# A change to a kernel

A Trainium2 kernel in raw Bass. Each change is traced through the code before it is run; then its result is given, and at the end why.

## The inputs

From the reference program:

~~~python
kernel_name = 'mk_xattn_ffn_d2_seqx_r4_3f2755'
~~~

The reference program's inputs, by name, type and shape:

~~~text
x: float32 [16, 128, 512]
ctx_2048: float32 [16, 128, 512]
L0_xattn_w_in: float32 [384, 128]
L0_xattn_b_in: float32 [384]
L0_xattn_w_out: float32 [128, 128]
L0_xattn_b_out: float32 [128]
L0_xattn_w_ct: float32 [128, 128]
L0_xattn_b_ct: float32 [128]
L0_ffn_weight1: bfloat16 [1408, 512]
L0_ffn_weight2: bfloat16 [1408, 512]
L0_ffn_weight3: bfloat16 [512, 1408]
L1_xattn_wq: float32 [512, 512]
L1_xattn_bq: float32 [512]
L1_xattn_wkv: float32 [1024, 512]
L1_xattn_bkv: float32 [1024]
L1_xattn_wp: float32 [512, 512]
L1_xattn_bp: float32 [512]
L1_ffn_gate_w: float32 [32, 512]
L1_ffn_bias: float32 [32]
L1_ffn_w_gate: float32 [32, 256, 512]
L1_ffn_w_up: float32 [32, 256, 512]
L1_ffn_w_down: float32 [32, 512, 256]
L1_ffn_sg: float32 [256, 512]
L1_ffn_su: float32 [256, 512]
L1_ffn_sd: float32 [512, 256]
~~~

## The kernel

This version passes the check below. Parts that the changes do not touch are left out, as marked.

~~~python
import math
from contextlib import ExitStack
import concourse.bass as bass
from concourse import mybir
ALU = mybir.AluOpType
ACT = mybir.ActivationFunctionType
AX = mybir.AxisListType
F32 = mybir.dt.float32
F16 = mybir.dt.float16
BF16 = mybir.dt.bfloat16
U32 = mybir.dt.uint32
P = 128
NB, S, D = 16, 128, 512
EPS = 1e-5
H0, D0 = 8, 16
H1, D1 = 16, 32
BAND = 64
WIN = P + 2 * BAND
QT = D // P
# ... lines 20 to 24 left out
WCOL = 3 * FF * D // P
# ... lines 26 to 31 left out
NE, TOPK = 32, 6
# ... lines 33 to 43 left out
def between(step):
    return step + 2.0 ** (math.frexp(step)[1] - 9)
# ... lines 46 to 49 left out
def phase_layer0_attention(nc, T, I):
    ctx = ExitStack()
    sb = lambda n, s, d: ctx.enter_context(nc.sbuf_tensor(n, s, d))
    T["used"] = []
    dma_sem = lambda n: T["ctx"].enter_context(nc.semaphore(n))
    def sem(n):
        T["used"].append(ctx.enter_context(nc.semaphore(n)))
        return T["used"][-1]
    x, wn = T["x"], T["wn"]
    ident, identb = T["ident"], T["identb"]
    X_AT = [0, 2, 4, 8, 12, NB]
    DVE_ROWS = 4
    NSUM = NB - DVE_ROWS
    w_in = sb("w_in", [P, 3, P], F32)
    w_out = sb("w_out", [P, P], F32)
    w_ct = sb("w_ct", [P, P], F32)
    bias = sb("bias0", [P, 5], F32)
    bv_row = sb("bv_row", [P, P], F32)
    mask = sb("band_mask", [P, 2, WIN], BF16)
    stats = sb("stats", [P, NB, 6], F32)
    mv = sb("mv", [P, NB, 2], F32)
    std = sb("std", [P, NB, 1], F32)
    rstd = sb("rstd", [P, NB, 1], F32)
    xn = sb("xn", [P, 2, D], F32)
    parts = sb("qk_parts", [P, 2, 3, D], BF16)
    resid = sb("qk_resid", [P, 2, D], F32)
    qst = sb("q_stack", [P, 2, H0, D], BF16)
    kst = sb("k_stack", [P, 2, H0, D], BF16)
# ... lines 78 to 84 stand in the diff
    ot = sb("o_t", [P, D], F32)
    ro = sb("relu_o", [P, D], F32)
    ctx_sb = sb("ctx_tile", [P, 2, D], F32)
    yy = sb("gated", [P, D], F32)
    sc1 = sb("absmax", [P, NBLK], BF16)
    rsc1 = sb("absmax_recip", [P, NBLK], F32)
    rep = sb("block_scale", [P, NBLK], BF16)
    sca = sb("sc_blocks", [SBP, 3, 2, BLK], BF16)
    scf = sb("sc_work", [SBP, 3, 2, BLK], F32)
    sums = sb("sc_sums", [P, 3], F32)
    mean = sb("sc_mean", [P, 3], BF16)
    am = sb("sc_am", [SBP, 3, 2], F32)
    qf = sb("sc_qf", [SBP, 3, 2], BF16)
    rqf = sb("sc_rqf", [SBP, 3, 2], F32)
    scb = sb("sc_bf", [SBP, 3, 2, BLK], BF16)
    lvl = sb("nf4_scaled", [P, 2, CH], BF16)
    above = sb("nf4_above", [P, 2, NLV, CH], F16)
    ident16 = sb("ident_f16", [P, P], F16)
    half16 = sb("nf4_half_step", [P, NLV - NDV, P], F16)
# ... lines 104 to 110 left out
    masked = sb("masked_scores", [P, 2, 2, WIN], BF16)
    ones = T["ones"]
    M = [ctx.enter_context(nc.psum_tensor(f"ps_max{k}", [P, 2, WIN], F32)) for k in range(2)]
    SP = [ctx.enter_context(nc.psum_tensor(f"ps_sc{k}", [P, 2, WIN], F32)) for k in range(2)]
# ... lines 115 to 119 left out
    dr_sc = nc.dram_tensor("dr_sc", [3, MBLK], BF16).ap()
    dr_rep = nc.dram_tensor("dr_rep", [3, MBLK], BF16).ap()
    s_w, s_wo, s_wn = dma_sem("a_weights"), dma_sem("a_weights_out"), [dma_sem(f"a_nf4_in{m}") for m in range(3)]
    s_x = [dma_sem(f"a_xin{k}") for k in range(len(X_AT) - 1)]
    s_scw, s_scr, s_repw, s_repr = (dma_sem(n) for n in ("a_sc_wr", "a_sc_rd", "a_rep_wr", "a_rep_rd"))
    s_pw = [[dma_sem(f"a_parts_wr{k}{g}") for g in range(2)] for k in range(2)]
    s_ld = [dma_sem("a_stack_g0"), dma_sem("a_stack_g1")]
    s_mw, s_mw0, s_mr0 = dma_sem("a_max_wr"), dma_sem("a_first_max_wr"), dma_sem("a_first_max_rd")
    s_mr = [dma_sem("a_max_rd0"), dma_sem("a_max_rd1")]
    s_ctx = [dma_sem("a_ctx0"), dma_sem("a_ctx1")]
    s_c, s_cx, s_ko, s_sc = sem("a_const"), sem("a_const_pool"), sem("a_k_ones"), sem("a_sc")
    s_st, s_mv, s_std, s_rstd = sem("a_bn"), sem("a_mv"), sem("a_std"), sem("a_rstd")
    s_sum, s_nf = sem("a_sc_sum"), sem("a_nf4")
    s_abs, s_fold, s_am = sem("a_nf4_magnitudes"), sem("a_nf4_fold"), sem("a_block_max")
    s_rs1, s_rs2 = sem("a_row_sum"), sem("a_square_sum")
    s_sg, s_cut, s_nmr = sem("a_nf4_sign"), sem("a_nf4_sign_at"), sem("a_neg_mean_rstd")
    s_i16, s_lv, s_ab, s_lm, s_nw = sem("a_ident_f16"), sem("a_nf4_scaled"), sem("a_nf4_above"), sem("a_nf4_mm"), sem("a_nf4_done")
    s_xn, s_proj, s_p1, s_res, s_p2, s_p3 = (sem(n) for n in
        ("a_xn", "a_proj", "a_part1", "a_resid", "a_part2", "a_part3"))
# ... lines 139 to 144 stand in the diff
    def ge(e, s, v):
        if not isinstance(v, int) or v > 0:
            e.wait_ge(s, v)
    def batches(e, body):
        for b in range(2):
            body(0, b, b, b == 0, False, False)
        with nc.Fori(1, NB // 2 - 1, engines=[e.engine], hint_back_edge=True) as j:
            for b in range(2):
                body(j, 2 * j + b, b, False, False, False)
        for b in range(2):
            body(NB // 2 - 1, NB - 2 + b, b, False, True, b == 1)
    def kept(kp):
        return (BAND, 2 * WIN) if kp == 0 else (0, 2 * WIN - BAND)
    def chunk_cols(qt):
        lo, hi = max(0, qt * P - BAND), min(D, qt * P + P + BAND)
        return lo, hi, lo - (qt * P - BAND)
    blocks = [(0, 8), (1, 8), (2, 22)]
    PRODUCTS = [(qst, 0, [(0, 0, 2), (2, 0, 3), (5, 0, 1)]), (kst, 1, [(0, 0, 3), (3, 0, 1), (4, 0, 2)])]
    NF_INC = 5
# ... lines 164 to 171 left out
    MNB = MBLK // P
    PIECES = [(m, lo, lo + MNB // 2, fold[:]) for m in (1, 2) for lo in (0, MNB // 2)]
    def load_x(e, k):
        lo, hi = X_AT[k:k + 2]
        e.dma_start(x[:, lo:hi, :], I["x"][lo:hi].rearrange("b s d -> s b d")).then_inc(s_x[k], 16)
    with nc.Block() as block:
        @block.sync
        def _(sp):
# ... lines 180 to 203 left out
            def max_back(b, g, u):
                sp.wait_ge(s_mw, 16 * u)
                sp.dma_start(qst[96:98, b, 4 * g:4 * g + 4, :],
# ... lines 207 to 211 left out
            def body(j, i, b, first, last, final):
                max_out(b, 1, 2 * i + 1)
                max_back(b, 1, 2 * i + 1)
                ge(sp, s_y, i - 1)
                sp.dma_start(ctx_sb[:, b, :], I["ctx"][bass.ds(i, 1), :, :].rearrange("o p d -> p (o d)")).then_inc(s_ctx[b], 16)
                if not last:
                    write_parts(i + 2, b)
                if not final:
                    max_out(1 - b, 0, 2 * i + 2)
                if not last:
                    sp.wait_ge(s_s, 16 * i + 8)
                    load_stack(i + 2, b, 0, 8 * (i - b) + 32)
                if not final:
                    max_back(1 - b, 0, 2 * i + 2)
                if not last:
                    sp.wait_ge(s_s, 16 * i + 16)
                    load_stack(i + 2, b, 1, 8 * (i - b) + 32)
            batches(sp, body)
        @block.gpsimd
        def _(pool):
            for m in (ident, identb):
                pool.memset(m[:], 0.0).then_inc(s_cx, 1)
            pool.memset(mask[:], 0.0).then_inc(s_cx, 1)
            pool.wait_ge(s_cx, 3)
            for m in (ident, identb):
                pool.affine_select(out=m[:], in_=m[:], compare_op=ALU.not_equal, fill=1.0, base=0,
                                   pattern=[[-1, P]], channel_multiplier=1).then_inc(s_cx, 1)
            pool.affine_select(out=mask[:], in_=mask[:], compare_op=ALU.is_ge, fill=NEG, base=0,
                               pattern=[[0, 2], [1, WIN]], channel_multiplier=-1).then_inc(s_cx, 1)
            pool.wait_ge(s_cx, 6)
            pool.affine_select(out=mask[:], in_=mask[:], compare_op=ALU.is_ge, fill=NEG, base=2 * BAND,
                               pattern=[[0, 2], [-1, WIN]], channel_multiplier=1).then_inc(s_cx, 1)
# ... lines 244 to 248 left out
            def gather_maxima(lo, hi):
                for m, nb in blocks[lo:hi]:
                    pool.dma_start(dr_sc[m].rearrange("(t p n) -> p t n", p=P, n=nb),
                                   sc1[:, m * 88:(m + 1) * 88].rearrange("p (t n) -> p t n", n=nb)).then_inc(s_scw, 16)
                pool.wait_ge(s_scw, 16 * hi)
                pool.dma_start(sca[:, lo:hi].rearrange("p m s k -> p m (s k)"),
                               dr_sc[lo:hi].rearrange("m (p k) -> p m k", p=SBP)).then_inc(s_scr, 16)
            def spread_scales(lo, hi):
                pool.dma_start(dr_rep[lo:hi].rearrange("m (p k) -> p m k", p=SBP),
                               scb[:, lo:hi].rearrange("p m s k -> p m (s k)")).then_inc(s_repw, 16)
                pool.wait_ge(s_repw, 16 if lo == 0 else 32)
                for m, nb in blocks[lo:hi]:
                    pool.dma_start(rep[:, m * 88:(m + 1) * 88].rearrange("p (t n) -> p t n", n=nb),
                                   dr_rep[m].rearrange("(t p n) -> p t n", p=P, n=nb)).then_inc(s_repr, 16)
            pool.wait_ge(s_x[0], 16)
            load_nf(0)
            for k in range(2, len(X_AT) - 1):
                load_x(pool, k)
            pool.wait_ge(s_cx, 7)
            pool.memset(kst[96:98], 1.0).then_inc(s_ko, 1)
            pool.wait_ge(s_am, 1)
            gather_maxima(0, 1)
            pool.wait_ge(s_mp, 2)
            pool.dma_start(dr_max[0].rearrange("c a t -> a c t"), mparts[:]).then_inc(s_mw0, 16)
            pool.wait_ge(s_mw0, 16)
            pool.dma_start(qst[96:98, 0, 0:4, :], dr_max[0].rearrange("c (h q) t -> c h (q t)", h=4)).then_inc(s_mr0, 16)
# ... lines 275 to 286 stand in the diff
            act.activation(std[:, 0, :], T["eps"][:, 0:1], ACT.Sqrt).then_inc(s_std, 1)
            act.wait_ge(s_std, 1)
            def root(lo, hi):
                act.wait_ge(s_mv, hi)
                act.activation(std[:, lo:hi], mv[:, lo:hi, 1:2], ACT.Sqrt, bias=T["eps"][:, 0:1]).then_inc(s_std, 1)
            root(0, 2)
            def first_part(i, b, k):
                act.wait_ge(s_proj, 2 * i + 1 + k)
                if k == 0 and (not isinstance(i, int) or i > 0):
                    for g in range(2):
                        act.wait_ge(s_pw[1 - b][g], (8 * (i - b) + 16) if b else 8 * i)
                act.activation(parts[:, k, 0, :], G[k][:], ACT.Identity, bias=bias[:, k:k + 1]).then_inc(s_p1, 1)
            def second_part(i, k):
                act.wait_ge(s_res, 2 * i + k + 1)
                act.activation(parts[:, k, 1, :], resid[:, k, :], ACT.Copy).then_inc(s_p2, 1)
            def norm_x(i, b):
                ge(act, s_proj, 2 * i - 2)
                ge(act, s_vp, i - 1)
                act.activation(xn[:, b, :], x[:, i, :], ACT.Identity, bias=nmr[:, i, :], scale=rstd[:, i, :]).then_inc(s_xn, 1)
            def nf4_sign(m, g, k):
                if k == NDV:
                    act.wait_ge(s_lv, m + 1)
                    ge(act, s_lm, m - 1)
                act.activation(above[:, g, k, :], lvl[:, g, :], ACT.Sign, bias=cut[:, k - NDV:k - NDV + 1]).then_inc(s_sg, 1)
            def exps(u, c):
                act.wait_ge(s_s, 8 * u + c + 1)
                ge(act, s_pv, 2 * u - 1 + (c // 4))
                a, z = kept(c // 4)
                act.activation(pt[:, c, :], SP[c % 2][:].rearrange("p a w -> p (a w)")[:, a:z], ACT.Exp, scale=D0 ** -0.5).then_inc(s_e, 1)
            def o_copy(u, g):
                act.wait_ge(s_pv, 2 * u + 2)
                ge(act, s_oT, u)
                act.activation(oc[:], O[:], ACT.Copy).then_inc(s_oc, 1)
            def ot_copy(i):
                act.wait_ge(s_ob, i + 1)
                ge(act, s_op, i)
                act.activation(ot[:], G[1][:], ACT.Copy).then_inc(s_otc, 1)
            def relu(i):
                act.wait_ge(s_op, i + 1)
                ge(act, s_y, i)
                act.activation(ro[:], G[0][:], ACT.Relu, bias=bias[:, 3:4]).then_inc(s_ro, 1)
            def magnitudes(k):
                m, lo, hi, buf = PIECES[k]
                act.wait_ge(s_wn[m], 16)
                if k > 0:
                    act.wait_ge(s_am, k + 1)
                act.activation(buf, blocked(wn[:, m * MCOL:(m + 1) * MCOL])[:, lo:hi, :], ACT.Abs).then_inc(s_abs, 1)
            def row_sum(b):
                n = b - DVE_ROWS
                act.wait_ge(s_x[[k for k in range(len(X_AT) - 1) if X_AT[k] <= b][-1]], 16)
                ge(act, s_rs1, n - 1)
# ... lines 338 to 356 left out
            act.activation(negmean[:, DVE_ROWS:NB], rsum[:, DVE_ROWS:NB], ACT.Copy, scale=-1.0 / D).then_inc(s_rs1, 1)
# ... lines 358 to 361 left out
            act.activation(std[:, DVE_ROWS:NB], sqsum[:, DVE_ROWS:NB], ACT.Sqrt, scale=1.0 / D, bias=T["eps"][:, 0:1]).then_inc(s_std, 1)
            act.wait_ge(s_cut, NSG)
            act.wait_ge(s_nmr, 2)
            def body(j, i, b, first, last, final):
                if isinstance(i, int) and i == 1:
                    act.wait_ge(s_nmr, 3)
                if not last:
                    norm_x(i + 2, b)
                for c in range(8):
                    exps(2 * i, c)
                    for k in SIGN_AT[0][c]:
                        nf4_sign(2 * i, 0, k)
                    if c == 2 and not first:
                        o_copy(2 * i - 1, 1)
                    if c in (2, 6) and first:
                        magnitudes(0 if c == 2 else 1)
                    if c in (2, 3) and not last:
                        first_part(i + 2, b, c - 2)
                    if c in (4, 5) and not last:
                        second_part(i + 2, c - 4)
                for c in range(8):
                    exps(2 * i + 1, c)
                    for k in SIGN_AT[1][c]:
                        nf4_sign(2 * i + 1, 1, k)
                    if c in (2, 6) and first:
                        magnitudes(2 if c == 2 else 3)
                    if c == 1 and not first:
                        ot_copy(i - 1)
                    if c == 3:
                        o_copy(2 * i, 0)
                    if c == 4 and not first:
                        relu(i - 1)
            batches(act, body)
# ... lines 395 to 402 left out
        def _(pe):
# ... lines 404 to 410 left out
            def proj_v(i, b):
                for t in range(QT):
                    mm = pe.matmul(G[0][:, t * P:(t + 1) * P], xn[:, b, t * P:(t + 1) * P], w_in[:, 2, :], start=True, stop=True)
                mm.then_inc(s_vp, 1)
            def smax(u, b, g, c):
                hp, qt = c // QT, c % QT
                lo, hi, off = chunk_cols(qt)
                m = M[c % 2]
                ge(pe, s_mx, 8 * u + c - 1)
                for k in range(2):
                    h = 4 * g + 2 * hp + k
                    mm = pe.matmul(m[:, k, off:off + hi - lo], qst[0:96, b, h, qt * P:qt * P + P],
                                   kst[0:96, b, h, lo:hi], start=True, stop=True)
                mm.then_inc(s_smax, 1)
            def max_t(u, g):
                pe.wait_ge(s_mx, 8 * u + 8)
                pe.transpose(G[g][0:16, 0:P], mx[:, g, :], ident[:]).then_inc(s_mT, 1)
            def scores(u, b, g, c):
                kp, j = c // 4, c % 4
# ... lines 430 to 446 stand in the diff
                    kt = 2 * kp + k
                    lo, hi, off = chunk_cols(kt)
                    for j in range(4):
                        mm = pe.matmul(O[32 * j:32 * j + 32, lo:hi], va[:, b, kt, 4 * g + j, :],
                                       pt[:, 4 * kp + j, k * WIN + off - kept(kp)[0]:k * WIN + off - kept(kp)[0] + hi - lo],
                                       start=(kt == 0), stop=(kt == QT - 1), skip_group_check=True)
                mm.then_inc(s_pv, 1)
            def o_turn(u):
                pe.wait_ge(s_oc, u + 1)
                for t in range(QT):
                    mm = pe.transpose(G[0][:, t * P:(t + 1) * P], oc[:, t * P:(t + 1) * P], ident[:])
                mm.then_inc(s_oT, 1)
            def o_back(i):
                pe.wait_ge(s_on, 2 * i + 2)
                for t in range(QT):
                    mm = pe.transpose(G[1][:, t * P:(t + 1) * P], on[:, t, :], ident[:])
                mm.then_inc(s_ob, 1)
            def out_proj(i):
                pe.wait_ge(s_otc, i + 1)
                pe.wait_ge(s_on, 2 * i + 2)
                pe.matmul(G[0][:], w_out[:], ot[:], start=True, stop=True).then_inc(s_op, 1)
            def ct(i):
                pe.wait_ge(s_y, i + 1)
                pe.matmul(G[1][:], w_ct[:], yy[:], start=True, stop=True).then_inc(s_ct, 1)
            def nf4_sum(m, g, ks):
                pe.wait_ge(s_ab, NF_INC * m + NF_INC)
                if ks[0] == 0:
# ... lines 474 to 507 left out
            def body(j, i, b, first, last, final):
                for c in range(8):
                    if c == 0:
                        if not final:
                            pe.wait_ge(s_ld[0], 96 * (i + 2))
                    if not final:
# ... lines 514 to 537 left out
                    if c == 4 and not final:
# ... lines 539 to 546 left out
                    if c == 6 and not first:
                        if not final:
# ... lines 549 to 552 left out
                for c in range(8):
                    if c == 0:
                        if not final:
                            pe.wait_ge(s_ld[1], 96 * (i + 2))
                    if not final:
# ... lines 558 to 561 left out
                    if c == 1:
# ... lines 563 to 567 left out
                        if not final:
# ... lines 569 to 572 left out
                            if isinstance(i, int) and i == 1:
# ... lines 574 to 580 left out
                    if c == 3 and not first:
                        if not final:
                            pe.wait_ge(s_mp, 4 * i + 6)
                        if isinstance(i, int) and i == 1:
# ... lines 585 to 600 left out
            pe.wait_ge(s_ko, 1)
            pe.wait_ge(s_wo, 16 * 4)
            batches(pe, body)
# ... lines 604 to 614 left out
        def _(dve):
# ... lines 616 to 649 left out
            def v_copy(i, b):
                dve.wait_ge(s_vp, i + 1)
                ge(dve, s_pv, 4 * i - 4)
                dve.tensor_tensor(va[:, b, :, :, 0:D0], G[0][:].rearrange("p (t h d) -> p t h d", t=QT, d=D0),
                                  bv_row[:].rearrange("p (o h d) -> p o h d", o=1, d=D0).broadcast_to((P, QT, H0, D0)),
                                  ALU.add).then_inc(s_v, 1)
            def take_max(u, g, c):
                hp, qt = c // QT, c % QT
                lo, hi, off = chunk_cols(qt)
# ... lines 659 to 662 left out
                dve.nop(nofuse=True)
                for k in range(2):
                    at = 8 * hp + QT * k + qt
                    op = dve.tensor_tensor_reduce(masked[:, c % 2, k, off:off + hi - lo], M[c % 2][:, k, off:off + hi - lo], mask[:, k, off:off + hi - lo],
                                                  1.0, -3e38, ALU.add, ALU.max, mx[:, g, at:at + 1])
                op.then_inc(s_mx, 1)
            def max_parts(u, g):
                mt = G[g][0:16, 0:P]
                dve.wait_ge(s_mT, u + 1)
                if isinstance(u, int) and u == 1:
# ... lines 673 to 679 left out
            def o_norm(i, g):
                u = 2 * i + g
                o4 = G[0][:].rearrange("p (a w) -> p a w", w=2 * D0)
                dve.wait_ge(s_oT, u + 1)
                ge(dve, s_on, u)
                dve.reciprocal(rs[:].rearrange("p (a o) -> p a o", o=1), o4[:, :, D0:D0 + 1]).then_inc(s_rs, 1)
# ... lines 686 to 688 left out
                dve.tensor_tensor(on[:, :, 64 * g:64 * g + 64].rearrange("p t (h d) -> p t h d", d=D0),
                                  o4[:, :, 0:D0].rearrange("p (t h) d -> p t h d", t=QT),
                                  rs[:].rearrange("p (t h o) -> p t h o", t=QT, o=1).broadcast_to((P, QT, 4, D0)),
# ... lines 692 to 709 left out
            def block_max(j):
# ... lines 711 to 715 left out
                dve.tensor_reduce(sc1[:, m * MNB + lo:m * MNB + hi], buf[:, :, 0:BLK // 8], AX.X, ALU.max).then_inc(s_am, 1)
# ... lines 717 to 721 left out
            def block_recip(lo, hi):
                at = slice(lo * MNB, hi * MNB)
                dve.wait_ge(s_am, 1 if lo == 0 else 5)
                chain(dve.tensor_scalar(rsc1[:, at], sc1[:, at], TINY, None, ALU.max))
                chain(dve.reciprocal(rsc1[:, at], rsc1[:, at]))
# ... lines 727 to 732 left out
            def block_scales(lo, hi):
# ... lines 734 to 747 left out
                dve.tensor_tensor(a, a, mean_of, ALU.add).then_inc(s_sc, 1)
            dve.wait_ge(s_wn[0], 16)
            dve.tensor_reduce(sc1[:, 0:MNB], blocked(wn[:, 0:MCOL]), AX.X, ALU.max, apply_absolute_value=True).then_inc(s_am, 1)
# ... lines 751 to 778 left out
            def nf4_weight(m):
                dve.wait_ge(s_lm, m + 1)
                dve.wait_ge(s_repr, 16 if isinstance(m, int) and m < 2 else 48)
# ... lines 782 to 785 left out
            def body(j, i, b, first, last, final):
                second = isinstance(i, int) and i == 1
                for c in range(8):
                    if not final:
# ... lines 790 to 794 left out
                    if c == 5 and not final:
# ... lines 796 to 813 left out
                for c in range(8):
                    if not final:
                        take_max(2 * i + 3, 1, c)
                    if c == 2 and not final:
# ... lines 818 to 838 left out
            batches(dve, body)
# ... lines 840 to 859 left out
def attention_weights(nc, ctx, nat):
    sb = lambda n, s, d: ctx.enter_context(nc.sbuf_tensor(n, s, d))
    sem = lambda n: ctx.enter_context(nc.semaphore(n))
    return {
        "bank": ctx.enter_context(nc.psum_tensor("c_r0", [P, D], F32)),
# ... lines 865 to 867 left out
        "scale": sb("c_wscale", [P, 2, KT], F32),
# ... lines 869 to 901 left out
def round_attention_weights(dve, W, ident, part):
# ... lines 903 to 906 left out
    elif part == 2:
        dve.wait_ge(s_wi, 2)
        dve.tensor_scalar(W["scale"][:], W["absmax"][:], 1.0 / 127.0, 1e-8, ALU.mult, ALU.max).then_inc(s_wi, 1)
        dve.wait_ge(s_wi, 3)
        dve.reciprocal(W["recip"][:], W["scale"][:]).then_inc(s_wi, 1)
# ... lines 912 to 921 left out
    elif part == 7:
        for t in range(KT):
            op = dve.tensor_scalar(W["diag"][:, t, :], ident[:], W["scale"][:, 1, t:t + 1], None, ALU.mult)
        op.then_inc(W["s_wch"], 1)
    else:
        dve.tensor_scalar(W["scale"][:, 0, :], W["scale"][:, 0, :], D1 ** -0.5, None, ALU.mult).then_inc(s_wi, 1)
def phase_layer0_ffn(nc, T, I, W):
    ctx = ExitStack()
    sb = lambda n, s, d: ctx.enter_context(nc.sbuf_tensor(n, s, d))
    T["used_ffn"] = []
    def sem(n):
        T["used_ffn"].append(ctx.enter_context(nc.semaphore(n)))
        return T["used_ffn"][-1]
    x, wn, ident, identb, ones = T["x"], T["wn"], T["ident"], T["identb"], T["ones"]
# ... lines 936 to 968 left out
    def ge(e, s, val):
        if not isinstance(val, int) or val > 0:
# ... lines 971 to 1006 left out
    with nc.Block() as block:
# ... lines 1008 to 1021 left out
        def _(pe):
# ... lines 1023 to 1030 left out
            for p, (what, n, _, _) in enumerate(order):
# ... lines 1032 to 1038 left out
                for t, (col, m, f) in enumerate(banks[n]):
                    mm = pe.transpose(bank16(PS[place(p)], BF16)[:, t * P:(t + 1) * P], wn[:, col:col + P], identb[:])
# ... lines 1041 to 1069 left out
            def body(g, last):
                for ft in range(FT):
                    n = g * FT + ft
                    hidden(n, g, ft, ft % 2)
                    if ft >= 1:
                        down(n - 1, g, ft - 1, (ft - 1) % 2)
                n = g * FT + LAST
                if not last:
                    pe.wait_ge(s_h, n + FREE)
                    turn_rows(XBANK[0], g + 1, 0)
                    turn_rows(XBANK[1], g + 1, 1)
                    pe.wait_ge(s_h, n + FREE + 1)
                    turn_rows(XBANK[2], g + 1, 2)
                    turn_rows(XBANK[3], g + 1, 3)
                down(n, g, LAST, LAST % 2)
            def weight_turn(n):
                for kt in range(KT):
                    mm = pe.transpose(bank16(PS[n], BF16)[:, kt * P:(kt + 1) * P], W["int"][:, 0, n, kt * P:(kt + 1) * P], identb[:])
# ... lines 1088 to 1103 left out
        def _(act):
# ... lines 1105 to 1121 left out
            def tile(n, ft, par):
                act.wait_ge(s_ab, 2 * n + 1)
                act.wait_ge(s_h, n + (FREE if ft == 0 else 1))
                act.activation(sa[:, par, :], A[par][:], ACT.Silu, scale=1.0 / XS).then_inc(s_si, 1)
# ... lines 1126 to 1128 left out
            def body(g, last):
                for ft in range(FT):
                    tile(g * FT + ft, ft, ft % 2)
                    if ft == 4 and not last:
                        root(g + 1)
                    if ft == 4 and last:
                        act.wait_ge(W["s_mv"], 1)
                        act.activation(W["std"][:, 0:EARLY], W["mv"][:, 0:EARLY, 1:2], ACT.Sqrt, bias=T["eps"][:, 0:1]).then_inc(W["s_std"], 1)
                if not last:
                    for t in (0, 2):
                        act.wait_ge(s_xT, GT * (g + 1) + t + 1)
                        copy_rows(copy, XBANK[t], g + 1, t).then_inc(s_xTa, 1)
# ... lines 1141 to 1145 left out
        def _(dve):
# ... lines 1147 to 1152 left out
            def row_stats(gi, t):
# ... lines 1154 to 1156 left out
                dve.nop(nofuse=True)
# ... lines 1158 to 1164 left out
            def split_rows(gi, t):
                i = GT * gi + t
                if not (isinstance(gi, int) and i < 2):
# ... lines 1168 to 1212 left out
            def body(g, last):
                for ft in range(FT):
                    tile(g * FT + ft, ft, ft % 2)
                    if last:
                        if ft == 0:
                            dve.wait_ge(s_st3, EARLY)
                            for b in range(EARLY):
                                op = dve.bn_aggr(W["mv"][:, b, :], T["stats"][:, b, :])
                            op.then_inc(W["s_mv"], 1)
                        if ft == LAST:
                            dve.wait_ge(W["s_std"], 1)
                            dve.reciprocal(W["rstd"][:, 0:EARLY], W["std"][:, 0:EARLY]).then_inc(W["s_rstd"], 1)
                        if 1 <= ft <= WEIGHT_PARTS:
                            round_attention_weights(dve, W, ident, ft - 1)
                    else:
                        if ft < GT:
                            row_stats(g + 1, ft)
                        elif ft == GT + 1:
                            invert(g + 1)
                        elif ft > GT + 1 and ft < 2 * GT + 2:
                            split_rows(g + 1, ft - GT - 2)
                if not last:
                    for t in (1, 3):
                        dve.wait_ge(s_xT, GT * (g + 1) + t + 1)
                        copy_rows(dve.tensor_copy, XBANK[t], g + 1, t).then_inc(s_xTd, 1)
                dve.wait_ge(s_o, FT * g + FT + FREE)
                for t in range(GT):
                    dve.scalar_tensor_tensor(out=rows(g, t), in0=O[t][:], scalar=hinv[:, 0:1], in1=rows(g, t),
                                             op0=ALU.mult, op1=ALU.add).then_inc(s_x2, 1)
                for t in range(0 if last else GT):
                    dve.wait_ge(s_x2, GT * g + GT + t + 1)
                    dve.bn_stats(T["stats"][:, bass.ds(GT * g + t, 1), :].rearrange("p o s -> p (o s)"), rows(g, t)).then_inc(s_st3, 1)
            groups(dve, body)
    ctx.close()
def phase_layer1_attention(nc, T, I, W):
    ctx = ExitStack()
    sb = lambda n, s, d: ctx.enter_context(nc.sbuf_tensor(n, s, d))
    sem = lambda n: ctx.enter_context(nc.semaphore(n))
    x, ident, identb, ones = T["x"], T["ident"], T["identb"], T["ones"]
# ... lines 1252 to 1255 left out
    w_int, w_s, diag, wkv, bqk, bv_row, bp_row = (W[k] for k in ("int", "scale", "diag", "kv", "bqk", "bv", "bp"))
# ... lines 1257 to 1276 left out
    pt = sb("c_probs_t", [P, 2, 4 * P], F32)
# ... lines 1278 to 1296 left out
    R = [W["bank"]] + [ctx.enter_context(nc.psum_tensor(f"c_r{k}", [P, D], F32)) for k in range(1, 3)]
# ... lines 1298 to 1309 left out
    def ge(e, s, val):
        if not isinstance(val, int) or val > 0:
# ... lines 1312 to 1327 left out
    with nc.Block() as block:
# ... lines 1329 to 1337 left out
            def body(g, par, first, last):
                if not last:
                    load(g + 1, 1 - par)
# ... lines 1341 to 1367 left out
        def _(pe):
            def weight_turn(n):
                m, t = n // KT, n % KT
                pe.wait_ge(s_wc, n - len(WB) + 1)
                for kt in range(KT):
                    mm = pe.transpose(w_bank(n)[:, kt * P:(kt + 1) * P], w_int[:, m, t, kt * P:(kt + 1) * P], identb[:])
                mm.then_inc(s_wT, 1)
            def k_proj(g, par, ot):
                bank, at = k_at(ot)
# ... lines 1377 to 1384 left out
                for kt in range(KT):
                    mm = pe.matmul(bank[:, at], wkv[:, kt, ot * P:(ot + 1) * P], ct[:, par, kt, :],
# ... lines 1387 to 1399 left out
            def xq_turn(g, bb):
# ... lines 1401 to 1405 left out
                for kt in range(KT):
                    mm = pe.transpose(bank16(R[1])[:, kt * P:(kt + 1) * P], xq[:, bb, kt * P:(kt + 1) * P], identb[:])
# ... lines 1408 to 1454 left out
            def pv(par, bb, ot):
                for j in range(4):
                    mm = pe.matmul(OB[32 * j:32 * j + 32, ot * P:(ot + 1) * P], v[:, par, bb, (4 * ot + j) * DH:(4 * ot + j + 1) * DH],
                                   pt[:, ot % 2, j * P:(j + 1) * P], start=True, stop=True, skip_group_check=True)
# ... lines 1459 to 1465 left out
            def oq_turn(i):
                pe.wait_ge(s_oq, i + 1)
                for t in range(KT):
                    mm = pe.transpose(bank16(R[2])[:, t * P:(t + 1) * P], oq[:, t * P:(t + 1) * P], identb[:])
# ... lines 1470 to 1555 left out
        def _(act):
# ... lines 1557 to 1565 left out
            def k_copy(g, par, ot):
                bank, at = k_at(ot)
                act.wait_ge(s_k, 4 * g + max(ot + 1, 2))
                for j in range(4):
                    rows = slice(32 * j, 32 * j + 32)
                    op = act.activation(kbd[par][rows, ot, :, j, :],
                                        bank[rows, at].rearrange("p (b m) -> p b m", b=GB),
# ... lines 1573 to 1591 left out
            def piece(g, par, k):
# ... lines 1593 to 1598 left out
                elif k == 4:
                    xq_copy(g, 1)
                    sx_copy(g)
                    if isinstance(g, int) and g == 0:
# ... lines 1603 to 1627 left out
            def body(g, par, first, last):
                for bb in range(GB):
                    i = 2 * g + bb
                    start = first and bb == 0
                    for ot in range(KT):
                        n = 4 * i + ot
                        if ot == 1 and not start and not (first and bb == 1):
                            oq_copy(i - 2)
                        if ot == 3 and bb == 1 and not last:
                            q_bias(g + 1, 1 - par, 0)
                        act.wait_ge(s_nm, n + 1)
                        ge(act, s_T, n - 1)
                        if ot == 0:
                            ge(act, s_rs, i - 1)
                        for j in range(4):
                            op = act.activation(pr[:, ot % 2, j, :], SB[ot % 2][:, j, :], ACT.Exp, bias=nm[:, ot % 2, j:j + 1],
                                                accum_out=sm[:, bb, 4 * ot + j:4 * ot + j + 1])
                        op.then_inc(s_ex, 1)
                        if ot == 0 and bb == 0:
                            q_bias(g, par, 1)
                        if ot == 1 and not start:
                            o_copy(i - 1)
                        if not last:
                            piece(g + 1, 1 - par, 4 * bb + ot)
                        if isinstance(g, int) and g == NG - 2 and bb == 1 and ot == 3:
                            act.wait_ge(s_hm, 1)
                            act.activation(stdh[:], mvh[:, :, 1:2], ACT.Sqrt, bias=T["eps"][:, 0:1]).then_inc(s_hsd, 1)
                        if last and 4 * bb + ot >= 2:
                            for m in range(2):
                                next_copy(2 * (4 * bb + ot - 2) + m)
# ... lines 1658 to 1662 left out
        def _(dve):
# ... lines 1664 to 1715 left out
            def p_copy(n, k):
                dve.wait_ge(s_T, n + 1)
                ge(dve, s_pv, n - 1)
                dve.tensor_copy(pt[:, k % 2, :], TB[k % 2][:]).then_inc(s_pc, 1)
# ... lines 1720 to 1773 left out
            def body(g, par, first, last):
                for bb in range(GB):
                    i = 2 * g + bb
                    start = first and bb == 0
                    for ot in range(KT):
                        n = 4 * i + ot
                        if ot == 2 and not start and not (first and bb == 1):
                            out_scale(i - 2, bb)
                        take_max(n, ot)
                        if ot == 0 and bb == 0:
                            q_scale(g, 1)
                        if not last:
                            early_piece(g + 1, 1 - par, 4 * bb + ot)
                        if ot == 0 and not start and not (first and bb == 1):
                            o_round(i - 2, bb)
                        if ot >= 1:
                            p_copy(n - 1, ot - 1)
                        elif not start:
                            p_copy(n - 1, 3)
                        if ot == 2 and not start and not (first and bb == 1):
                            add_x(i - 2)
                        if isinstance(g, int) and g == NG - 2 and bb == 1 and ot == 2:
                            dve.wait_ge(s_st, HL)
                            for b in range(HL):
                                op = dve.bn_aggr(mvh[:, b, :], T["stats"][:, b, :])
                            op.then_inc(s_hm, 1)
                        if not last:
                            late_piece(g + 1, 4 * bb + ot)
                        if ot == 3 and not start:
                            o_norm(i - 1, 1 - bb)
                        if last and bb == 0 and ot == 0:
                            dve.wait_ge(s_hsd, 1)
                            dve.reciprocal(rstdh[:], stdh[:]).then_inc(s_hr, 1)
# ... lines 1807 to 1816 left out
def phase_layer1_moe(nc, T, I, out):
    ctx = ExitStack()
    sb = lambda n, s, d: ctx.enter_context(nc.sbuf_tensor(n, s, d))
    sem = lambda n: ctx.enter_context(nc.semaphore(n))
# ... lines 1821 to 1843 left out
    s_sc, s_sh, s_bk = sem("d_scatter"), sem("d_last_shared_wr"), sem("d_last_back")
    def ge(e, s, val):
        if not isinstance(val, int) or val > 0:
# ... lines 1847 to 1870 left out
    mask = sb("d_mask", [P, NB, NE], F32)
# ... lines 1872 to 1905 left out
    s_g, s_u, s_si, s_in, s_cl, s_y, s_add = (sem(n) for n in
# ... lines 1907 to 1924 left out
    def old(e):
        return not isinstance(e, int) or e >= 2
    with nc.Block() as block:
        @block.gpsimd
        def _(pool):
            pool.memset(val[:, :, NE:], UNUSED).then_inc(s_k, 1)
            pool.iota(iof[:], [[1, CAP]], base=0, channel_multiplier=0, allow_small_or_imprecise_dtypes=True).then_inc(s_k, 1)
            pool.iota(dump[:], [[S0, 2]], base=NB * P, channel_multiplier=1, allow_small_or_imprecise_dtypes=True).then_inc(s_k, 1)
# ... lines 1933 to 1935 left out
            pool.affine_select(out=tri[:], in_=oneb[:], compare_op=ALU.is_ge, fill=0.0, base=-1,
                               pattern=[[1, P]], channel_multiplier=-1).then_inc(s_k, 1)
            pool.tensor_copy(ios[:], iof[:]).then_inc(s_k, 1)
            pool.wait_ge(s_ch, SOFTPLUS + 1)
            pool.iota(vals[:, :, :, 0], [[0, NB], [0, NE]], base=0, channel_multiplier=1,
                      allow_small_or_imprecise_dtypes=True).then_inc(s_kv, 1)
            pool.iota(vals[:, :, :, 1], [[P, NB], [0, NE]], base=0, channel_multiplier=0,
# ... lines 1943 to 1949 left out
            def gather(e, buf, q):
                here = isinstance(e, int) and e < 4
                pool.wait_ge(s_lst, 5 * q + (3 if here else 5))
                if here:
                    at, at_pair = gidx[:, e:e + 1], gpair[:, e // 2:e // 2 + 1]
                else:
                    at, at_pair = gst[:, buf, 0:1], gsp[:, buf // 2, 0:1]
# ... lines 1957 to 1963 left out
                pool.nop(nofuse=True)
                pool.indirect_dma_start(xg[:, buf, :], None, h_dram,
                                        bass.IndirectOffsetOnAxis(ap=at, axis=0)).then_inc(s_gt[buf], 16)
                if buf % 2 == 0:
                    if not here:
                        pool.wait_ge(s_gpi, pair - 1)
                    pool.nop(nofuse=True)
                    pool.indirect_dma_start(xgp[:, buf // 2, :], None, h_dram,
                                            bass.IndirectOffsetOnAxis(ap=at_pair, axis=0)).then_inc(s_gp[buf // 2], 16)
            def scatter(e, par, start):
# ... lines 1974 to 1977 left out
                else:
                    pool.wait_ge(s_sc, 32 * e)
                for a in range(2):
                    pool.wait_ge(s_yo, 2 * e + a + 1)
                    pool.nop(nofuse=True)
                    pool.indirect_dma_start(out, bass.IndirectOffsetOnAxis(ap=sst[rows_of[a], par, a:a + 1], axis=0),
                                            yo[a][:, par, :], None, compute_op=ALU.add).then_inc(s_sc, 16)
# ... lines 1985 to 1988 left out
            def body(q, first, build, last):
                if build:
                    quad_vals(q + 2)
                for k in range(4):
                    e = 4 * q + k
                    if k == 0:
                        gather(e + 3, 3, q)
                    elif not last:
                        gather(e + 3, k - 1, q + 1)
                    if not (first and k == 0):
                        scatter(e - 1, (k + 1) % 2, first and k == 1)
# ... lines 2000 to 2002 left out
        def _(sp):
# ... lines 2004 to 2014 left out
            def body(q, first, build, last):
                for k in range(4):
                    e = 4 * q + k
                    if not (last and k >= 2):
                        sp.wait_ge(s_um, e + 1)
                        load_gu(sp, e + 2, k % 2)
                    if not (first and k == 0) and not (last and k == 3):
                        sp.wait_ge(s_dn, 2 * e)
                        load_down(sp, e + 1, (k + 1) % 2)
            quads(sp, body)
            sp.wait_ge(s_sc, 32 * NE)
# ... lines 2026 to 2032 left out
        def _(pe):
# ... lines 2034 to 2075 left out
            def shared_up(j):
                ge(pe, s_in, 2 * j)
# ... lines 2078 to 2082 left out
            def shared_down(j, tiles=range(4)):
                pe.wait_ge(s_cl, 2 * j + 2)
                for c in tiles:
# ... lines 2086 to 2098 left out
            def turn(e, par, buf, q):
# ... lines 2100 to 2102 left out
                if isinstance(e, int) and e == 0:
# ... lines 2104 to 2112 left out
            def up(e, par, start):
# ... lines 2114 to 2116 left out
                if start:
                    pe.wait_ge(s_in, 2 * NS)
# ... lines 2119 to 2130 left out
            def down(e, par):
                pe.wait_ge(s_wd[par], 8 * (e - par) + 16)
                pe.wait_ge(s_it, e + 1)
                for a in range(2):
                    if isinstance(e, int) and e == 0:
# ... lines 2136 to 2166 left out
            def body(q, first, build, last):
                for k in range(4):
                    e, par = 4 * q + k, k % 2
                    up(e, par, first and k == 0)
                    if k < 3:
                        turn(e + 1, 1 - par, k + 1, q)
                    elif not last:
                        turn(e + 1, 1 - par, 0, q + 1)
                    if not (first and k == 0):
                        down(e - 1, 1 - par)
                    if first and k == 0:
                        lists_half(1, 0)
                        lists_half(1, 1)
                    if k == 0 and not last:
                        lists_turn(q + 1)
                    if k >= 2 and build:
                        lists_half(q + 2, k - 2)
# ... lines 2184 to 2190 left out
        def _(act):
# ... lines 2192 to 2199 left out
            act.activation(tmp[1][:], tmp[0][:], ACT.Exp, scale=-1.0).then_inc(s_act, 1)
# ... lines 2201 to 2228 left out
            def weigh(e, par):
                for a in range(2):
                    act.wait_ge(s_dn, 2 * e + a + 1)
                    if a == 0 and old(e):
                        act.wait_ge(s_sc, 32 * (e - 1))
                    weight = gw[:, bass.ds(e, 1), a:a + 1].rearrange("p o a -> p (o a)")
                    if a == 0:
                        op = act.activation(yo[0][:, par, :], YB[0][:], ACT.Copy, scale=weight)
                    else:
                        for k in range(2):
                            part = slice(S1 * k, S1 * k + S1)
                            op = act.activation(yo[1][:, par, k * H2:(k + 1) * H2], YB[1][part, 0:H2], ACT.Copy, scale=weight[part])
# ... lines 2241 to 2249 left out
            def body(q, first, build, last):
                for k in range(4):
                    e, par = 4 * q + k, k % 2
                    silu(e, first and k == 0)
                    if not (last and k == 3):
                        x_copy(e + 1, 1 - par)
                    if k == 0 and not last:
                        list_copy(q + 1)
                    if not (first and k == 0):
                        weigh(e - 1, 1 - par)
# ... lines 2260 to 2263 left out
        def _(dve):
# ... lines 2265 to 2269 left out
            def gated(j):
                for it in range(IT):
                    dve.wait_ge(s_u, 2 * j + it + 1)
                    dve.wait_ge(s_si, 2 * j + it + 1)
                    dve.tensor_tensor(si[:, j % 2, it, :], si[:, j % 2, it, :], UB[it][:], ALU.mult).then_inc(s_in, 1)
                for it in range(IT):
                    dve.wait_ge(s_in, 2 * j + it + 1)
# ... lines 2277 to 2285 left out
            def onehots(q, half, tiles):
                if tiles[0] == 0 and not (isinstance(q, int) and q == 0):
                    dve.wait_ge(s_lm, 2 * q + half - 1)
                for tl in tiles:
# ... lines 2290 to 2292 left out
                if tiles[-1] == HT - 1:
                    op.then_inc(s_oh, 1)
            def list_done(q):
                m = [LSTEPS * q]
                def step(op):
# ... lines 2298 to 2305 left out
                step(dve.tensor_tensor(tok[:], lists[:, :, :, 0], lists[:, :, :, 1], ALU.add))
# ... lines 2307 to 2310 left out
                step(dve.tensor_scalar(lw[:], lists[:, :, :, 5], -1.0, 1.0, ALU.mult, ALU.add))
                step(dve.tensor_tensor(lw[:], lw[:], dump[:].rearrange("p (a o) -> p a o", o=1).broadcast_to((P, 2, 4)), ALU.mult))
                step(dve.tensor_tensor(tok[:], tok[:], lw[:], ALU.add))
                dve.tensor_copy(of(sidx), tok[:]).then_inc(s_lst, 1)
                step(dve.tensor_tensor(lw[:], lists[:, :, :, 2], lists[:, :, :, 3], ALU.add))
# ... lines 2316 to 2335 left out
            chain(dve.reciprocal(mask[:], em[:]))
            dve.wait_ge(s_act, 2)
            chain(dve.tensor_tensor(c_[:], c_[:], mask[:], ALU.mult))
# ... lines 2339 to 2402 left out
            def body(q, first, build, last):
                for k in range(4):
                    e, par = 4 * q + k, k % 2
                    dve.wait_ge(s_sl, e + 1)
                    dve.wait_ge(s_um, e + 1)
                    if old(e):
                        dve.wait_ge(s_dn, 2 * e - 2)
                    dve.tensor_tensor(it_[:, par].rearrange("p i c -> p (i c)"), gs[:], UP.rearrange("p i c -> p (i c)"), ALU.mult).then_inc(s_it, 1)
                    if not (last and k == 3):
                        x_copy(e + 1, 1 - par)
                    if k == 1 and not last:
                        list_done(q + 1)
                    if build and k < 2:
                        onehots(q + 2, 0, range(4 * k, 4 * k + 4))
                    elif build and k == 2:
                        onehots(q + 2, 1, range(HT))
# ... lines 2419 to 2423 left out
def build(nc, I, out):
    with ExitStack() as ctx:
        sb = lambda n, s, d: ctx.enter_context(nc.sbuf_tensor(n, s, d))
        T = {
# ... lines 2428 to 2430 left out
            "identb": sb("identb", [P, P], BF16),
# ... lines 2432 to 2438 left out
        with nc.sbuf_tensor("nf4_w", [P, WCOL], BF16) as wn, ExitStack() as kept, ExitStack() as ahead:
            T["wn"] = wn
            phase_layer0_attention(nc, T, I)
            nat = kept.enter_context(nc.sbuf_tensor("c_wnat", [P, 2, KT, D], F32))
            T["gate_banks"] = [kept.enter_context(nc.psum_tensor(f"d_sg{k}", [P, D], F32)) for k in range(2)]
# ... lines 2444 to 2455 left out
def host_layout(inp):
# ... lines 2457 to 2460 left out
    turn = np.array([D0 * (4 * g + h) + d for g in range(2) for d in range(D0) for h in range(4)])
    rows = np.concatenate([turn, P + turn, 2 * P + np.arange(P)])
    tiles = lambda w: c(w.transpose(0, 2, 1).reshape(w.shape[0], -1, P, w.shape[1]).transpose(0, 2, 1, 3))
    return {
# ... lines 2465 to 2486 left out
        "sh_gu": tiles(np.concatenate([a["L1_ffn_sg"], a["L1_ffn_su"]], 0)[None])[0],
        "sh_d": tiles(a["L1_ffn_sd"][None])[0],
        "ex_gu": tiles(np.concatenate([a["L1_ffn_w_gate"], a["L1_ffn_w_up"]], 1)),
        "ex_d": tiles(a["L1_ffn_w_down"]),
# ... lines 2491 to 2496 left out
    I = {k[3:]: nc.dram_tensor(k, v.shape, mybir.dt.from_np(v.dtype), kind="ExternalInput").ap() for k, v in arrays.items()}
# ... lines 2498 to 2501 left out
~~~

## The check

Each version is built for the chip and then run in the instruction-level simulator with its race detector on. The run must end, and the outputs must be finite and agree with the reference within bounds. A version can fail by a data race, a semaphore race, a deadlock, NaN or inf, wrong values, a read of memory that it has not written, or a refusal by the build. The simulator fills memory that was never written with NaN and refuses most reads of bytes that still belong to an earlier tile.

## Change 1, to the kernel above

~~~diff
--- before.py
+++ after.py
@@ -78,7 +78,9 @@
     va = sb("v_ones", [P, 2, QT, H0, 2 * D0], F32)
     mx = sb("row_max", [P, 2, 4 * QT], F32)
     mparts = sb("max_parts", [16, 2, P], BF16)
-    pt = sb("probs_t", [P, 8, 2 * WIN - BAND], F32)
+    KEPT = 2 * WIN - BAND
+    pt_flat = sb("probs_t", [P, 8 * KEPT + BAND], F32)
+    pt = pt_flat[:, 0:8 * KEPT].rearrange("p (c w) -> p c w", c=8)
     oc = sb("o_cols", [P, D], F32)
     rs = sb("o_recip", [P, 16], F32)
     on = sb("o_rows", [P, QT, H0 * D0], F32)
@@ -139,6 +141,7 @@
     s_vp, s_v = sem("a_v_proj"), sem("a_v")
     s_smax, s_mx, s_mT, s_mp = sem("a_smax"), sem("a_max"), sem("a_max_t"), sem("a_max_parts")
     s_s, s_e, s_pv = sem("a_scores"), sem("a_exp"), sem("a_pv")
+    s_in = sem("a_probs_in_band")
     s_oc, s_oT, s_rs, s_on = sem("a_o_copy"), sem("a_o_turn"), sem("a_o_recip"), sem("a_o_norm")
     s_ob, s_otc, s_op, s_ro = sem("a_o_back"), sem("a_ot_copy"), sem("a_out"), sem("a_relu")
     s_y, s_ct, s_x1 = sem("a_gated"), sem("a_ct"), sem("a_x1")
@@ -275,12 +278,30 @@
             pool.wait_ge(s_ld[0], 192)
             load_nf(1)
             load_nf(2)
-            pool.wait_ge(s_sc, 1)
-            spread_scales(0, 1)
-            pool.wait_ge(s_am, 5)
-            gather_maxima(1, 3)
-            pool.wait_ge(s_sc, 2)
-            spread_scales(1, 3)
+            def band(u, c):
+                kp = c // 4
+                tiles = lambda at, step: pt_flat[:, c * KEPT + at:c * KEPT + at + 2 * step].rearrange("p (s w) -> p s w", s=2)[:, :, 0:P]
+                pool.wait_ge(s_e, 8 * u + c + 1)
+                low, high = (tiles(0, WIN - BAND), tiles(BAND, WIN)) if kp == 0 else (tiles(0, WIN), tiles(P, WIN - BAND))
+                pool.affine_select(out=low, in_=low, compare_op=ALU.is_ge, fill=0.0, base=BAND if kp == 0 else 0,
+                                   pattern=[[-BAND if kp == 0 else 0, 2], [1, P]], channel_multiplier=-1)
+                pool.affine_select(out=high, in_=high, compare_op=ALU.is_ge, fill=0.0, base=0,
+                                   pattern=[[0 if kp == 0 else BAND, 2], [-1, P]], channel_multiplier=1).then_inc(s_in, 1)
+            def body(j, i, b, first, last, final):
+                for c in range(8):
+                    band(2 * i, c)
+                if first:
+                    pool.wait_ge(s_sc, 1)
+                    spread_scales(0, 1)
+                for c in range(8):
+                    band(2 * i + 1, c)
+                    if c == 4 and isinstance(i, int) and i == 1:
+                        pool.wait_ge(s_sc, 2)
+                        spread_scales(1, 3)
+                if first:
+                    pool.wait_ge(s_am, 5)
+                    gather_maxima(1, 3)
+            batches(pool, body)
         @block.scalar
         def _(act):
             act.wait_ge(s_c, 2)
@@ -430,17 +451,14 @@
                 h = 4 * g + j
                 ge(pe, s_e, 8 * u + c - 1)
                 s = SP[c % 2]
-                a, z = kept(kp)
-                pe.matmul(s[:].rearrange("p a w -> p (a w)")[:, a:z], identb[:],
-                          mask[:].rearrange("p a w -> p (a w)")[:, a:z], start=True, stop=False)
                 for k in range(2):
                     kt = 2 * kp + k
                     lo, hi, off = chunk_cols(kt)
                     mm = pe.matmul(s[:, k, off:off + hi - lo], kst[0:98, b, h, kt * P:(kt + 1) * P],
-                                   qst[0:98, b, h, lo:hi], start=False, stop=(k == 1))
+                                   qst[0:98, b, h, lo:hi], start=True, stop=True)
                 mm.then_inc(s_s, 1)
             def pv(u, b, g, kp):
-                pe.wait_ge(s_e, 8 * u + 4 * kp + 4)
+                pe.wait_ge(s_in, 8 * u + 4 * kp + 4)
                 if kp == 0:
                     ge(pe, s_oc, u)
                 for k in range(2):
~~~

### Trace

1. The diff, hunk by hunk.
 - Hunk 1: `probs_t` becomes flat `pt_flat` [P, 8*KEPT + BAND]; `pt` is a view [P, 8, KEPT] of it.
 - Hunk 2: a new semaphore `s_in`.
 - Hunk 3: Pool's straight-line scale work moves into a `body` run by `batches`. A new `band(u, c)` zeroes out-of-band probabilities in `pt_flat` with two in-place `affine_select`s.
 - Hunk 4: `scores` loses the mask matmul into `SP`, and its two products become `start=True, stop=True`. `pv` waits on `s_in` instead of `s_e`.

2. Sizes. WIN = 128 + 128 = 256 and KEPT = 512 - 64 = 448, so `pt_flat` has 8*448 + 64 = 3648 fp32 columns. That is 64 columns, or 256 bytes, more per partition than before. The growth is small and the total cannot be formed from the printed lines. `pt[:, c, :]` covers columns 448c to 448c+447, and `exps` writes `a:z`, which is 448 columns for both values of kp. The shapes agree.

3. Do the slices in `tiles` leave the tensor? The widest for kp = 0 is `tiles(BAND, WIN)`, ending at 448c + 64 + 512; at c = 3 that is 1920. For kp = 1, `tiles(0, WIN)` ends at 448c + 512, and `tiles(P, WIN - BAND)` at 448c + 128 + 384. At c = 7 both give 3136 + 512 = 3648, exactly the end. After `[:, :, 0:P]` the bytes touched stay in the chunk: 64 + 256 + 128 = 448 for kp = 0 and 128 + 192 + 128 = 448 for kp = 1. In bounds.

4. Is the band the same as the old mask's? The mask kept w >= p and w <= p + 128.
 - kp = 0, low: s = 0 starts at chunk column 0, where w = 64 + x, and the test is 64 + x - p >= 0. s = 1 starts at 192, where w = x, and the base falls to 0. Both match.
 - kp = 0, high: starts at 64 and 320, where w = 128 + x; the test p - x >= 0 matches.
 - kp = 1, low: starts at 0 and 256, where w = x; the test x - p >= 0 matches.
 - kp = 1, high: starts at 128 (w = 128 + x, test p - x >= 0) and at 320 (w = 64 + x, test 64 + p - x >= 0). Both match.
 The columns outside each test satisfy it for every p. The values are right if the two selects run one after the other.

5. PSUM without the mask matmul. Does `exps` read a column nobody writes? For kp = 0, kt = 0 gives lo, hi, off = 0, 192, 64, so columns 64..255; kt = 1 gives 64, 320, 0, so 256..511. `exps` reads 64..511. For kp = 1, kt = 2 writes 0..255, kt = 3 writes 256..447, and 0..447 is read. Everything is covered. Both products share one 2 KiB bank, and the second `start=True` clears the first's bits. The Trainium skill's PSUM page says the clear touches bits and not data, and nothing accumulates afterwards, so this closes.

6. Could unmasked scores break the exponential? They are no longer held below the in-band maximum, so a result can exceed 1. The select then replaces it with 0.0. Overflow of fp32 would need an exponent above 88; with D0 = 16 and scale 0.25 nothing printed points there.

7. Order between engines. `exps` increments `s_e` and `band` waits `8u + c + 1`. `band` increments `s_in` once per chunk, and `pv` waits `8u + 4kp + 4`: at u = 0, values 4 and 8; at u = 31, 252 and 256, the last equal to the total of 32*8. The next write of a chunk waits on `s_pv` at `2u - 1 + c//4`; for u = 1, c = 0 that is 1, so pv(0, 0) has finished, and it had waited for Pool. ACT to Pool to PE and back is ordered. `s_in` comes from `sem()` like its neighbours.

8. Can Pool's new order lock? Pool reaches band(0, 0) after `gather_maxima(0, 1)` and the first maxima's DMAs, with no wait on pv. spread_scales(0, 1) follows band(0, 7), which needs `s_e` = 8; those exps need only scores. exps of u = 1 need pv(0, *), which needs bands 0..7, already issued. `s_am` = 5 is awaited after band(1, 7); ACT's `magnitudes` calls lie in trip 0. `s_sc` = 2 is awaited in trip 1 after band(3, 4), after the second gather was issued. DVE's consumer of `s_repr` sits in left-out lines, so its exact place cannot be checked; the printed lines show no cycle.

9. The two selects inside one `band`, same engine: does anything order them, and do they share bytes? The lines are `pool.affine_select(out=low, in_=low, ...)` with no increment, then at once `pool.affine_select(out=high, in_=high, ...).then_inc(s_in, 1)`.
 - At kp = 0, low s = 0 covers chunk columns 0..127 and high s = 0 covers 64..191, so 64..127 belong to both. For s = 1, 192..319 and 320..447 are disjoint.
 - At kp = 1, low s = 0 (0..127) and high s = 0 (128..255) are disjoint, but low s = 1 (256..383) and high s = 1 (320..447) share 320..383.
 The second select reads and rewrites 64 columns that the first writes, in every chunk. It is a read after write and a write after write on Pool.

10. Does Pool's queue close that? The Trainium skill's GPSIMD page says completion gates whoever waits on the semaphore and does not hold back the next Pool instruction. Its stated silicon hazard concerns partitions written by a different core, while here each core serves its own 16 partitions in both selects. So on the chip a core's loop may well come out right. That does not supply a completion edge between the two instructions, and the check judges by edges. The kernel's own setup treats the same pair as needing one: the mask's first in-place select does `.then_inc(s_cx, 1)`, then `pool.wait_ge(s_cx, 6)`, then the second in-place select. Only Pool's own work feeds those `s_cx` counts among the printed lines. The same holds for the memsets before `pool.wait_ge(s_cx, 3)`. In `band` the only wait, on `s_e`, comes before both selects. Nothing lies between them.

11. Neighbouring bands touch different chunks, so no second overlap arises. The low select's completion is seen by PE only through the high select's increment, which is the same missing edge again.

12. Weighing. Arithmetic, bounds, PSUM coverage and the cross-engine counts hold. The one fault is the unordered overlap of `low` and `high` in `pt_flat`, met at band(0, 0) on every schedule. Values would probably be right if the cores run in order, so the race detector is the likely reporter. The forecast is a data race on Pool; the remaining doubt is whether the detector takes Pool's in-order queue as an ordering.

Verdict before the run: it fails with a data race (chance of passing: 17 in 100).

### Result

The version failed with a data race.

~~~text
RaceCondition: Single-core race (core 0)
READ(probs_t) without proper synchronization with prior op WRITE(probs_t) which is Pool instruction #24, but this READ is only synchronized with Pool instructions through #17.
Prior Instruction I-361 :  PL TensorScalarAffineSelect wait:S[a_exp]>=1 out=[dt.float32@probs_t_set:[[3648, 128], [192, 2], [1, 128]]] in=[R[Pool_zero], dt.float32@probs_t_set:[[3648, 128], [192, 2], [1, 128]]] base=64 pattern=[[-64, 2], [1, 128]] channel_multiplier=-1 compare_op=AluOpType.is_ge fill_value=nan 
Current Instruction I-362 :  PL TensorScalarAffineSelect out=[dt.float32@probs_t_set+64:[[3648, 128], [256, 2], [1, 128]]] in=[R[Pool_zero], dt.float32@probs_t_set+64:[[3648, 128], [256, 2], [1, 128]]] base=0 pattern=[[0, 2], [-1, 128]] channel_multiplier=1 compare_op=AluOpType.is_ge fill_value=nan  update:S[a_probs_in_band]++1
~~~

## Trying a fix

Step 9 found it: I-361 is `low` of band(0, 0), waiting `a_exp` >= 1; I-362 is `high`, starting at +64. The prior write is Pool #24; the read is synchronized only through #17. Pool must wait for each `low` completion before `high`.

~~~diff
--- before.py
+++ after.py
@@ -285,5 +285,6 @@
                 low, high = (tiles(0, WIN - BAND), tiles(BAND, WIN)) if kp == 0 else (tiles(0, WIN), tiles(P, WIN - BAND))
                 pool.affine_select(out=low, in_=low, compare_op=ALU.is_ge, fill=0.0, base=BAND if kp == 0 else 0,
-                                   pattern=[[-BAND if kp == 0 else 0, 2], [1, P]], channel_multiplier=-1)
+                                   pattern=[[-BAND if kp == 0 else 0, 2], [1, P]], channel_multiplier=-1).then_inc(s_in, 1)
+                pool.wait_ge(s_in, 16 * u + 2 * c + 1)
                 pool.affine_select(out=high, in_=high, compare_op=ALU.is_ge, fill=0.0, base=0,
                                    pattern=[[0 if kp == 0 else BAND, 2], [-1, P]], channel_multiplier=1).then_inc(s_in, 1)
@@ -459,5 +460,5 @@
                 mm.then_inc(s_s, 1)
             def pv(u, b, g, kp):
-                pe.wait_ge(s_in, 8 * u + 4 * kp + 4)
+                pe.wait_ge(s_in, 16 * u + 8 * kp + 8)
                 if kp == 0:
                     ge(pe, s_oc, u)
~~~

Both selects now count on `s_in`: Pool waits 16u + 2c + 1, which includes the current `low`, and PE waits 16u + 8kp + 8, after four full chunks. The last total is 512, and no semaphore or SBUF space is added. The new wait depends only on Pool work already issued, so it closes no cycle. Remaining risks are an ordering fault behind the first one, a lock over the moved scale work in left-out lines, and overflow of unmasked scores. Chance of passing: 85 in 100.

The patched version passed the check.

The run confirms that one increment and one wait between the selects end the race and that the doubled counts agree; nothing was run on a chip. This cures the fault and keeps the change. It gives up the overlap of each chunk's two selects across the Q7 cores. With these operands the wait is needed. Operands cut so that they share no column would be another cure: at `kp == 0`, `s = 0`, `low` needs only columns 0..63, and at `kp == 1`, `s = 1`, `high` needs only columns 384..447, since each test holds on the shared columns for every partition.

## Why change 1 failed

The rule comes from the message: a Pool instruction that reads what an earlier one wrote needs a completion edge; queue order does not count. Before the change the mask went in by matmul, and no printed Pool line touched `pt`. Chip: unclear. By the Trainium skill's GPSIMD page a core starts the next instruction once its own share is done; both selects keep each core on its own partitions.

The trace in hindsight. The forecast was right, and steps 9 and 10 decided it.

Step 11's "which is the same missing edge again" does not hold. The message faults the second select's read, not a read by PE, and an increment on the last of several instructions is used elsewhere: in `take_max` only the second of two writes to `mx` carries `s_mx`. In the patched version the low select counts on `s_in` too, because Pool itself needs that edge.

The sizes, mask tests, PSUM columns and counts recount correctly. The result settles step 12's doubt: the detector does not take Pool's queue as an ordering between a Pool write and a later Pool read of the same bytes. Step 6's overflow remark was a guess; the patched version stays finite on these inputs. Step 8 rested partly on left-out DVE lines, but it is false that the consumer of `s_repr` sits in them: `dve.wait_ge(s_repr, ...)` is printed in `nf4_weight`; the call of that function and the rest of its body are left out.

To carry over. When one pass over a buffer is split into two in-place Pool instructions, compute the column ranges of both operands for every block; any shared column needs a completion edge between them, such as an increment and a wait, or operands cut so that they share none.
